# A change to a kernel

A Trainium2 kernel in raw Bass. Each change is traced through the code before it is run; then its result is given, and at the end why.

## The inputs

From the reference program:

~~~python
kernel_name = 'mk_gnn_preln_d4_gnn_r32_2cb539'
~~~

The reference program's inputs, by name, type and shape:

~~~text
x: float32 [3125, 128]
src: int32 [50000]
dst: int32 [50000]
edge_weight: float32 [50000]
L0_gnn_weight: float32 [128, 128]
L0_gnn_bias: float32 [128]
L1_gnn_Wl: float32 [128, 128]
L1_gnn_bl: float32 [128]
L1_gnn_Wr: float32 [128, 128]
L1_gnn_br: float32 [128]
L2_gnn_gat_W0: float32 [8, 128, 16]
L2_gnn_gat_a0_src: float32 [8, 16]
L2_gnn_gat_a0_dst: float32 [8, 16]
L2_gnn_gat_W1: float32 [8, 128, 128]
L2_gnn_gat_a1_src: float32 [8, 128]
L2_gnn_gat_a1_dst: float32 [8, 128]
L2_gnn_gcn_W0: float32 [128, 128]
L2_gnn_gcn_W1: float32 [128, 128]
L3_gnn_t: float32 [10, 128]
L3_gnn_init_weight: float32 [1, 128, 128]
L3_gnn_root_weight: float32 [1, 1, 128, 128]
L3_gnn_bias: float32 [1, 1, 1, 128]
~~~

## The kernel

This version passes the check below. Parts that the changes do not touch are left out, as marked.

~~~python
from contextlib import ExitStack
import concourse.bass as bass
from concourse import mybir
F32, BF16 = mybir.dt.float32, mybir.dt.bfloat16
I32, U32, I16 = mybir.dt.int32, mybir.dt.uint32, mybir.dt.int16
ALU = mybir.AluOpType
ACT = mybir.ActivationFunctionType
AX_X = mybir.AxisListType.X
P = 128
D = 128
N = 3125
NB = -(-N // P)
# ... lines 13 to 19 stand in the diff
BIG = 1e30
STEPS = 10
GUARD = 5000
class Lane:
    def __init__(self, sem):
# ... lines 25 to 33 left out
    def do(self, make, *waits):
        self.wait(*waits)
        self.count += 1
        self.ops.append(lambda e: make(e).then_inc(self.sem, 1))
        return (self.sem, self.count)
    def quiet(self, make, *waits):
        self.wait(*waits)
        self.ops.append(make)
    def last(self):
        return (self.sem, self.count)
    def chain(self, make, *waits):
        return self.do(make, self.last(), *waits)
class Landing:
    def __init__(self, sem):
        self.sem, self.count = sem, 0
    def dma(self, lane, make, *waits):
        lane.wait(*waits)
        self.count += 16
        lane.ops.append(lambda e: make(e).then_inc(self.sem, 16))
        return (self.sem, self.count)
    def last(self):
        return (self.sem, self.count) if self.count else None
class Serial:
# ... lines 57 to 102 left out
                put(lane, run)
    def close(self, lane):
        assert self.head(self.items) is lane
        turn = self.turns[id(lane)]
        lane.ops.append(lambda e: e.sem_inc(turn, 16))
# ... lines 108 to 114 stand in the diff
        WORDS = 53200
        CW = NB * NP // 2
        arena = ctx.enter_context(nc.sbuf_tensor("arena", [P, WORDS], F32))
        banks = ctx.enter_context(nc.psum_tensor("banks", [P, 8, 512], F32))
        def at(word, shape, dt=F32, parts=P):
# ... lines 120 to 122 left out
            w = n if dt in (F32, I32, U32) else -(-n // 2)
            assert word + w <= WORDS, (word, w)
            v = arena[0:parts, word:word + w]
# ... lines 126 to 132 left out
        class Space:
            def __init__(self, word, end=WORDS):
                self.word, self.end = word, end
            def get(self, shape, dt=F32, parts=P):
                n = 1
                for s in shape:
                    n *= s
                v = at(self.word, shape, dt, parts)
                self.word += n if dt in (F32, I32, U32) else -(-n // 2)
                assert self.word <= self.end, "the arena is full"
                return v
# ... lines 144 to 148 left out
        ctx.enter_context(nc.allow_non_contiguous_dma(reason="columns of single words, in small numbers"))
# ... lines 150 to 156 left out
        def barrier():
            for lane in lanes:
                for other in lanes:
                    if other.count:
                        lane.wait(other.last())
                for x in landings:
                    lane.wait(x.last())
        def dram(name, shape, dt=F32):
            return nc.dram_tensor(name, shape, dt).ap()
        h_table = dram("h_table", [NP, D])
        x_rows = dram("x_rows", [NP, D])
        h_rows = dram("h_rows", [NP, D])
        gat0_table = dram("gat0_table", [NP, D + H])
        gat1_table = dram("gat1_table", [NP, 2 * D + H])
        ed_table = [dram(f"ed_table{i}", [NP, H]) for i in range(2)]
        adj_rows = dram("adj_rows", [P, CW])
        dst_flat = dram("dst_flat", [1, NC * P + 2], I32)
        src_flat = dram("src_flat", [1, NC * P + 2], I32)
        weight_flat = dram("weight_flat", [1, NC * P + 2])
# ... lines 176 to 198 left out
                    deco(body)
        keep = Space(CW)
        wide = keep.get([3 * P])
        ident = wide[:, P:2 * P]
        identb = keep.get([P], BF16)
# ... lines 204 to 217 stand in the diff
        CF = at(0, [CW])
        ACC0 = at(keep_end, [NP])
        AGG = at(keep_end, [NP])
        odeg = at(keep_end + NP + NB * 3 * D // 2, [NB])
        ld = landing("ld")
# ... lines 223 to 225 left out
        ti = tmpi.get([WIN], I32)
        tq = tmpi.get([1], I32)
        tp = tmpi.get([1], I32)
        tpf = tmpi.get([1])
        pool.do(lambda e: e.memset(wide, 0.0))
        pool.chain(lambda e: e.affine_select(out=wide, in_=wide, compare_op=ALU.not_equal, fill=1.0, base=P,
                                             pattern=[[-1, 3 * P]], channel_multiplier=1))
        pool.do(lambda e: e.memset(ones, 1.0))
        pool.do(lambda e: e.memset(onesb, 1.0))
        pool.do(lambda e: e.iota(ti, [[1, WIN]], base=0, channel_multiplier=0))
        pool.do(lambda e: e.iota(tq, [[0, 1]], base=0, channel_multiplier=1))
        pool.do(lambda e: e.iota(tp, [[0, 1]], base=0, channel_multiplier=1))
# ... lines 238 to 254 stand in the diff
            pool.do(lambda e, v=raw[k][:, T - 1, :], x=fills[k]: e.memset(v, x))
        srcs = {"s": a["src"], "d": a["dst"], "w": a["edge_weight"]}
        tok = []
        for i, k in enumerate("sdw"):
            z = landing(f"edges_{k}")
# ... lines 260 to 269 left out
        for t in range(T):
            dve.do(lambda e, t=t: e.tensor_scalar(rf[:, t, :], df[:, t, :], df[:, t, 0:1], None, ALU.subtract), dve.last())
        tabs = dve.last()
        gtile = s0.get([2], I32)
        pool.do(lambda e: e.memset(gtile, GUARD))
        nr = NC - (T - 1) * P
        for i, (k, table) in enumerate((("s", src_flat), ("d", dst_flat), ("w", weight_flat))):
            flat = table[0:1, :]
            guard = gtile[0:1, 0:1] if k != "w" else gtile[0:1, 0:1].bitcast(F32)
            st.dma(sp, lambda e, k=k, flat=flat: e.dma_start(flat[:, 1:1 + (T - 1) * P * P].rearrange("o (t p e) -> (o p) t e", p=P, e=P), raw[k][:, 0:T - 1, :]), tok[i], pool.last())
            st.dma(sp, lambda e, k=k, flat=flat: e.dma_start(flat[:, 1 + (T - 1) * P * P:1 + NC * P].rearrange("o (p e) -> (o p) e", e=P), raw[k][0:nr, T - 1, :]))
            st.dma(sp, lambda e, flat=flat, guard=guard: e.dma_start(flat[:, 0:1], guard))
            st.dma(sp, lambda e, flat=flat, guard=guard: e.dma_start(flat[:, NC * P + 1:NC * P + 2], guard))
        prev = {}
        for i, (v, o) in enumerate(((sf, SRC), (rf, REL), (raw["w"], WT))):
            for t in range(T):
                n = min(P, NC - t * P)
                bk = (i * T + t) % 4
                tr = pe.do(lambda e, v=v, t=t, n=n, bk=bk: e.transpose(banks[:, bk, 0:n], v[0:n, t, :], ident[0:n, 0:n]),
                           tabs, tok[2], c0, prev.get(bk))
                prev[bk] = dve.do(lambda e, o=o, t=t, n=n, bk=bk: e.tensor_copy(o[:, t * P:t * P + n], banks[:, bk, 0:n]), tr)
        for t in range(T):
            n = min(P, NC - t * P)
            tr = pe.do(lambda e, t=t, n=n: e.matmul(banks[:, 4, t * P:t * P + n], df[0:n, t, 0:1].broadcast_to([n, P]),
# ... lines 294 to 306 stand in the diff
        dve.do(lambda e: e.memset(bad, 0.0))
        count_of(0, cmp[:, :, 1:P], lambda e: e.tensor_tensor(cmp[:, :, 1:P], df[:, :, 1:P], df[:, :, 0:P - 1], ALU.is_lt))
        count_of(1, cmp, lambda e: e.tensor_scalar(cmp, rf, float(WIN), None, ALU.is_ge))
        dve.chain(lambda e: e.tensor_tensor(step[:, 0:NC - 1], FB[:, 1:NC], FB[:, 0:NC - 1], ALU.subtract))
# ... lines 311 to 320 stand in the diff
            dve.wait(dve.last())
            stats, mv, rs = space.get([NB, 6]), space.get([NB, 2]), space.get([NB])
            for b in range(n):
                dve.do(lambda e, b=b: e.bn_stats(stats[:, b, :], X[:, b, :]), ready)
            t = dve.last()
# ... lines 326 to 331 left out
            for b in range(n):
                dve.do(lambda e, b=b: e.tensor_scalar(Y[:, b, :], X[:, b, :], mv[:, b, 0:1], rs[:, b:b + 1],
                                                      ALU.subtract, ALU.mult), t)
            return dve.chain(lambda e: e.tensor_scalar_max(Y, Y, 0.0))
        def load_x(X):
            z = dve.do(lambda e: e.memset(X[:, NB - 1, :], 0.0))
            f = N // P
            ld.dma(sp, lambda e: e.dma_start(X[:, 0:f, :], a["x"][0:f * P, :].rearrange("(b p) f -> p b f", p=P)), z)
            return ld.dma(sp, lambda e: e.dma_start(X[0:N - f * P, f, :], a["x"][f * P:N, :]))
        def first_norm():
            s1 = Space(keep_end)
            X, Hh = s1.get([NB, D]), s1.get([NB, D])
# ... lines 344 to 351 stand in the diff
        env = {}
        def firsts(lane, c0, n):
            env["tags"] = tag = env.get("tags", 0) + 1
            def op(e):
                regs = [e.alloc_register(f"first{tag}_{k}") for k in range(n)]
                e.reg_load(regs, FI[0:1, c0:c0 + n])
                for k, r in enumerate(regs):
                    env[(id(lane), c0 + k)] = e.snap(r, donate=True, min_val=0, max_val=N)
                env[(id(lane), "regs")] = regs
            lane.ops.append(op)
        def release(lane):
            def op(e):
                for r in env[(id(lane), "regs")]:
                    e.free_register(r)
            lane.ops.append(op)
        def window(lane, ap, c):
            v = env[(id(lane), c)]
            if len(ap.shape) == 3:
                return ap[:, :, bass.ds(v, WIN)]
            return ap[:, bass.ds(v, WIN)]
# ... lines 372 to 442 stand in the diff
        def groups(width=4):
            return [(b, min(width, NB - b)) for b in range(0, NB, width)]
        def load_row(z, v, row):
            return z.dma(sp, lambda e: e.dma_start(v, row.partition_broadcast(P)))
        def row_of(ap):
# ... lines 448 to 450 left out
        def layer0_nodes():
            s3 = Space(keep_end)
            s3.get([NP])
# ... lines 454 to 459 left out
            for g, (b0, n) in enumerate(groups()):
                bk = g % 4
                for b in range(b0, b0 + n):
                    m = pe.do(lambda e, b=b, b0=b0, bk=bk: e.matmul(
                        banks[:, bk, (b - b0) * D:(b - b0 + 1) * D], ACC0[:, b * P:(b + 1) * P], W0, start=True, stop=True),
                        wready, freed.get(g - 4))
                xs = X[:, b0:b0 + n, :]
                u = dve.do(lambda e, xs=xs, bk=bk, n=n: e.tensor_tensor(
                    xs, xs, banks[:, bk, 0:n * D].rearrange("p (b f) -> p b f", f=D), ALU.add), m, xready)
                freed[g] = u
            dve.chain(lambda e: e.tensor_tensor(X, X, B0.unsqueeze(1).broadcast_to([P, NB, D]), ALU.add))
# ... lines 471 to 473 left out
            barrier()
        def split3(src, parts, tmp, *waits):
            hi, mid, lo = parts
            dve.do(lambda e: e.tensor_copy(hi, src), *waits)
            dve.chain(lambda e: e.tensor_tensor(tmp, src, hi, ALU.subtract))
            dve.chain(lambda e: e.tensor_copy(mid, tmp))
            return dve.chain(lambda e: e.tensor_tensor(lo, tmp, mid, ALU.subtract))
        def layer1_sums():
            s4 = Space(keep_end)
            s4.get([NP])
# ... lines 484 to 494 left out
            CT = [s4.get([NH[0] * P], BF16) for _ in range(2)]
# ... lines 496 to 498 left out
            for half in range(2):
# ... lines 500 to 502 left out
                for db in range(NB):
                    k = it % 2
                    tb = 4 + 2 * k
                    for i in range(nh):
                        bank, col = tb + i // 8, (i % 8) * P
                        m = pe.do(lambda e, i=i, bank=bank, col=col, db=db, sb0=sb0: e.transpose(
                            banks[:, bank, :].bitcast(BF16)[:, col:col + P], C[:, sb0 + i, db * P:(db + 1) * P], identb),
                            bank_free.get(it - 2))
                    e1 = act.do(lambda e, k=k, tb=tb: e.activation(CT[k][:, 0:8 * P], banks[:, tb, :].bitcast(BF16), ACT.Copy),
# ... lines 512 to 514 left out
                    if it % 2 == 0:
                        dve.do(lambda e, b=it // 2: e.tensor_reduce(odeg[:, b:b + 1], C[:, b, :], AX_X, ALU.add))
# ... lines 517 to 539 left out
            barrier()
        def layer1_nodes():
            s5 = Space(keep_end + NP)
            X = s5.get([NB, D])
# ... lines 544 to 560 left out
            for g, (b0, n) in enumerate(groups()):
                k = g % 2
                hr = hl[k].dma(sp, lambda e, b0=b0, n=n, k=k: e.dma_start(Hl[k][:, 0:n, :], blocks(h_rows)[:, b0:b0 + n, :]), hl_free.get(g - 2))
                for i in range(n):
                    m = pe.do(lambda e, i=i, k=k: e.transpose(banks[:, 6 + k, i * P:(i + 1) * P], Hl[k][:, i, :], ident), hr, ht_free.get(g - 2))
                hl_free[g] = m
                hc = act.do(lambda e, k=k, n=n: e.activation(Ht[k][:, 0:n * P], banks[:, 6 + k, 0:n * P], ACT.Copy), m, ht_free.get(g - 2))
# ... lines 568 to 575 left out
                dve.do(lambda e, v=v, p2=p2, b0=b0, n=n: e.tensor_tensor(v, p2, rd[:, b0:b0 + n].unsqueeze(2).broadcast_to([P, n, D]), ALU.mult), dve.last(), m, t2_free)
                dve.chain(lambda e, v=v, p1=p1: e.tensor_tensor(v, v, p1, ALU.add))
                bank_free[g] = dve.last()
                dve.chain(lambda e, v=v, n=n: e.tensor_tensor(v, v, Bl.unsqueeze(1).broadcast_to([P, n, D]), ALU.add))
# ... lines 580 to 586 left out
                dve.chain(lambda e, v=v, b0=b0, n=n: e.tensor_tensor(v, v, nrm[:, b0:b0 + n].unsqueeze(2).broadcast_to([P, n, D]), ALU.mult))
                xs = X[:, b0:b0 + n, :]
                dve.chain(lambda e, v=v, xs=xs: e.tensor_tensor(xs, xs, v, ALU.add), xready)
                t2_free = dve.last()
            barrier()
            s6 = Space(keep_end)
            H2 = s6.get([NB, D])
            s6 = Space(keep_end + 2 * NP)
            layer_norm(X, H2, s6)
            st.dma(sp, lambda e: e.dma_start(blocks(x_rows), X), dve.last())
            barrier()
        RING = 40
        ACC = at(0, [H + 1, NP])
        SACC = at(keep_end, [NP], parts=H + 1)
        ring_at = (H + 1) * NP
        X1, X2 = at(ring_at, [NB, D]), at(ring_at + NP, [NB, D])
        node_at = keep_end + NP
        gat = [{k: a[f"L2_gnn_{v}"] for k, v in (("W", f"gat_W{i}"), ("src", f"gat_a{i}_src"), ("dst", f"gat_a{i}_dst"))}
               for i in range(2)]
        def scores(i, Hn, V, ES, space):
            K = D // H if i == 0 else D
            Wg, av, pr = (space.get([H, K]) for _ in range(3))
            Ht = [space.get([4 * D]) for _ in range(2)]
            w = ld2.dma(sp, lambda e: e.dma_start(Wg, gat[i]["W"].rearrange("h f k -> f h k")), dve.last(), pe.last())
            for j, k in enumerate(("src", "dst")):
                r = ld2.dma(sp, lambda e, k=k: e.dma_start(av.rearrange("p h k -> p (h k)"), gat[i][k].rearrange("h k -> (h k)").partition_broadcast(P)), dve.last())
                dve.do(lambda e: e.tensor_tensor(pr, Wg, av, ALU.mult), r, dve.last())
                dve.chain(lambda e, j=j: e.tensor_reduce(V[:, j * H:(j + 1) * H], pr, AX_X, ALU.add))
            vt = dve.last()
            hfree, bfree = {}, {}
            for g, (b0, n) in enumerate(groups()):
                k = g % 2
                for q in range(n):
                    m = pe.do(lambda e, q=q, k=k, b0=b0: e.transpose(banks[:, 6 + k, q * P:(q + 1) * P], Hn[:, b0 + q, :], ident), vt, hfree.get(g - 2))
                hc = act.do(lambda e, k=k, n=n: e.activation(Ht[k][:, 0:n * P], banks[:, 6 + k, 0:n * P], ACT.Copy), m, bfree.get(g - 2), vt)
# ... lines 622 to 626 left out
        def layer2_tables0():
            H2 = at(keep_end, [NB, D])
            space = Space(keep_end + NP)
# ... lines 630 to 632 left out
            st.dma(sp, lambda e: e.dma_start(blocks(gat0_table)[:, :, D:D + H], ES[:, :, 0:H]))
            st.dma(sp, lambda e: e.dma_start(blocks(ed_table[0]), ES[:, :, H:2 * H]))
            barrier()
        def layer2_edges(i):
            table, row = (gat0_table, D + H) if i == 0 else (gat1_table, 2 * D + H)
# ... lines 638 to 647 stand in the diff
            MF, MN = ([space.get([P], parts=64) for _ in range(R3)] for _ in range(2))
            Z = [space.get([64]) for _ in range(2)]
            ZT = [space.get([P], parts=64) for _ in range(R3)]
            FW = space.get([P], parts=64)
            ML = [space.get([P], parts=64) for _ in range(R4)]
# ... lines 653 to 676 stand in the diff
                T["dl", b] = dl[b % 2].dma(sp, lambda e, b=b, ap=ap: e.dma_start(DLI[b % 2], ap), get(("dlf", b - 2)))
            def s1(b):
# ... lines 679 to 695 stand in the diff
                    dve.do(lambda e: e.tensor_scalar(MF[k3], d[:, 1:P + 1], d[:, 0:1], -BIG, ALU.not_equal, ALU.mult), get(("m", b - R3)))
                    dve.do(lambda e: e.tensor_scalar(MN[k3], d[:, 1:P + 1], d[:, P + 1:P + 2], -BIG, ALU.not_equal, ALU.mult))
                    T["flags", b] = dve.chain(lambda e: e.tensor_scalar(EQ[k2], EQ[k2], -BIG, None, ALU.mult))
# ... lines 699 to 712 stand in the diff
                    T["z", b] = dve.do(lambda e: e.tensor_tensor(
                        z, banks[:, 1, 0:BC * H].rearrange("p (c h) -> p c h", h=H), G[:, s:s + BC, D:D + H], ALU.add),
                        T["edm", b], *[T["g", c] for c in range(c0, c0 + BC)], get(("zt", b - 2)))
                    T["zr", b] = dve.chain(lambda e: e.scalar_tensor_tensor(Z[k2], Z[k2], 0.2, Z[k2], ALU.mult, ALU.max))
                def turn_logits():
                    T["zt", b] = pe.do(lambda e: e.transpose(banks[0:64, 2, 0:P], Z[k2], ident), T["zr", b], get(("ztc", b - 1)))
                    T["ztc", b] = act.do(lambda e: e.activation(ZT[k3], banks[0:64, 2, 0:P], ACT.Copy), T["zt", b], get(("d", b - R3)), get(("bw", b - R3)))
                def scans():
                    dve.do(lambda e: e.tensor_tensor_scan(FW, EQ[k2][:, 0:P], ZT[k3], -BIG, ALU.add, ALU.max), T["ztc", b], T["flags", b], dve.last())
                    T["bw", b] = dve.do(lambda e: e.tensor_tensor_scan(ML[k4][:, ::-1], EQ[k2][:, P:0:-1], FW[:, ::-1], -BIG, ALU.add, ALU.max),
                                        dve.last(), get(("ex", b - R4 + 1)), get(("m", b - R4)))
                return [one_hot, turn, flags, expand, logits, turn_logits, scans]
            def s2(b):
                k4, k3, k2 = b % R4, b % R3, b % 2
                def exchange():
                    me = ML[k4]
                    pr = ML[(b - 1) % R4] if b else None
                    ne = ML[(b + 1) % R4] if b < NBATCH - 1 else None
# ... lines 731 to 738 left out
                def maxima():
                    o = banks[0:64, 3, 0:2]
                    dve.do(lambda e: e.scalar_tensor_tensor(MM, MF[k3], o[:, 0:1], ML[k4], ALU.add, ALU.max), T["ex", b], dve.last())
                    T["m", b] = dve.chain(lambda e: e.scalar_tensor_tensor(MM, MN[k3], o[:, 1:2], MM, ALU.add, ALU.max))
                    T["d", b] = dve.chain(lambda e: e.tensor_tensor(DF[k2], ZT[k3], MM, ALU.subtract), get(("p", b - 2)))
                def expo():
                    x = act.do(lambda e: e.activation(DF[k2], DF[k2], ACT.Exp), T["d", b])
                    T["p", b] = pe.do(lambda e: e.transpose(banks[:, 3, P:P + 64], DF[k2], ident[0:64, 0:64]), x, get(("a", b - 1)))
# ... lines 747 to 784 stand in the diff
                    rows_of(p)
                    gathers(p)
                steps = []
                if 1 <= p <= NBATCH:
                    steps2 = s2(p - 1)
                else:
                    steps2 = []
                steps1 = s1(p) if p < NBATCH else []
                steps = steps1 + steps2
                main = [chunk(p - 2, j) for j in range(BC)] if p >= 2 else []
                for j in range(max(len(steps), len(main))):
                    if j < len(main):
# ... lines 797 to 803 stand in the diff
                m = pe.do(lambda e, b=b: e.transpose(banks[:, 0, b * (H + 1):(b + 1) * (H + 1)], SACC[:, b * P:(b + 1) * P], ident[0:H + 1, 0:H + 1]))
            dve.do(lambda e: e.tensor_scalar_max(SV, banks[:, 0, 0:NB * (H + 1)].rearrange("p (b h) -> p b h", h=H + 1), 1e-16), m)
            return dve.chain(lambda e: e.reciprocal(SV, SV))
        def layer2_nodes0():
# ... lines 808 to 815 left out
            for g, (b0, n) in enumerate(groups()):
                k = g % 2
                for q in range(n):
                    b = b0 + q
                    for h in range(H):
                        pe.quiet(lambda e, b=b, q=q, h=h, k=k: e.matmul(
                            banks[:, 2 + k, q * D + h * K:q * D + (h + 1) * K], ACC[:, h, b * P:(b + 1) * P], Wg[:, h, :], start=True, stop=True), w, bfree.get(g - 2))
                    m = pe.do(lambda e, b=b, q=q, k=k: e.matmul(banks[:, 4 + k, q * D:(q + 1) * D], ACC[:, H, b * P:(b + 1) * P], Wc, start=True, stop=True))
                dve.do(lambda e, b0=b0, n=n, k=k: e.tensor_tensor(
                    X1[:, b0:b0 + n, :].rearrange("p b (h k) -> p b h k", h=H), banks[:, 2 + k, 0:n * D].rearrange("p (b h k) -> p b h k", h=H, k=K),
                    SV[:, b0:b0 + n, 0:H].unsqueeze(3).broadcast_to([P, n, H, K]), ALU.mult), m, dve.last())
                bfree[g] = dve.do(lambda e, b0=b0, n=n, k=k: e.tensor_tensor(
                    X2[:, b0:b0 + n, :], banks[:, 4 + k, 0:n * D].rearrange("p (b f) -> p b f", f=D),
                    SV[:, b0:b0 + n, H:H + 1].broadcast_to([P, n, D]), ALU.mult))
# ... lines 830 to 834 left out
            dve.chain(lambda e: e.scalar_tensor_tensor(X1, X1, 0.0, EX, ALU.max, ALU.add))
            barrier()
# ... lines 837 to 842 left out
            st.dma(sp, lambda e: e.dma_start(blocks(ed_table[1]), ES[:, :, H:2 * H]))
            barrier()
        def layer2_nodes1():
# ... lines 846 to 848 left out
            PR = [space.get([H, D]) for _ in range(2)]
# ... lines 850 to 856 left out
            for b in range(NB):
                k = b % 2
                for h in range(H):
                    pe.quiet(lambda e, b=b, h=h, k=k: e.matmul(
                        banks[:, 2 + 2 * k + h // 4, (h % 4) * D:(h % 4 + 1) * D], ACC[:, h, b * P:(b + 1) * P], Wg[:, h, :], start=True, stop=True), w, bfree.get(b - 2))
                m = pe.do(lambda e, b=b, k=k: e.matmul(banks[:, 6 + k, 0:D], ACC[:, H, b * P:(b + 1) * P], Wc, start=True, stop=True))
                dve.do(lambda e, b=b, k=k: e.tensor_tensor(
                    PR[k], banks[:, 2 + 2 * k:4 + 2 * k, :].rearrange("p a (h f) -> p (a h) f", f=D),
                    SV[:, b, 0:H].unsqueeze(2).broadcast_to([P, H, D]), ALU.mult), m, dve.last())
                bfree[b] = dve.do(lambda e, b=b, k=k: e.tensor_scalar(C2[:, b, :], banks[:, 6 + k, 0:D], SV[:, b, H:H + 1], 0.0, ALU.mult, ALU.max))
                dve.do(lambda e, b=b, k=k: e.tensor_reduce(X2[:, b, :], PR[k].rearrange("p h f -> p f h"), AX_X, ALU.add), dve.last())
            dve.chain(lambda e: e.tensor_tensor(X2, X2, C2, ALU.max))
            dve.chain(lambda e: e.tensor_tensor(X1, X1, X2, ALU.add), xr)
# ... lines 870 to 872 left out
            barrier()
        def layer3(diffusion):
            restored = landing("adj_restored")
            c_ready = restored.dma(act, lambda e: e.dma_start(CF, adj_rows)) if diffusion is None else None
            space = Space(tables_at)
            UU = [space.get([NB, 3 * D], BF16) for _ in range(2)]
            TB = space.get([STEPS, D])
            dinv, dinv2 = space.get([NB]), space.get([NB])
            R = 3
            HB = [space.get([D]) for _ in range(R)]
# ... lines 883 to 886 left out
            tr = ld2.dma(sp, lambda e: e.dma_start(tn, a["L3_gnn_t"].rearrange("k f -> f k")))
# ... lines 888 to 899 left out
            def windows():
# ... lines 901 to 911 left out
                for k in range(STEPS - 1, -1, -1):
                    new, old = UU[k % 2], UU[(k + 1) % 2]
                    for db in range(NB):
                        r, r2, bk = n % R, n % 2, n % 6
# ... lines 916 to 921 left out
                        if k < STEPS - 1:
                            acc = banks[:, bk, 0:3 * D]
# ... lines 924 to 950 left out
            barrier()
# ... lines 952 to 993 left out
        def serial(fill):
            barrier()
# ... lines 996 to 1001 left out
            barrier()
# ... lines 1003 to 1012 left out
        def scatter(s, table, cols, key, other, values, biggest=False):
# ... lines 1014 to 1070 left out
        def any_attention(i2):
            table, row = (gat0_table, D + H) if i2 == 0 else (gat1_table, 2 * D + H)
# ... lines 1073 to 1127 left out
        def regular():
# ... lines 1129 to 1138 left out
            barrier()
        def any_edges():
# ... lines 1141 to 1150 left out
            barrier()
# ... lines 1152 to 1178 left out
~~~

## The check

Each version is built for the chip and then run in the instruction-level simulator with its race detector on. The run must end, and the outputs must be finite and agree with the reference within bounds. A version can fail by a data race, a semaphore race, a deadlock, NaN or inf, wrong values, a read of memory that it has not written, or a refusal by the build. The simulator fills memory that was never written with NaN and refuses most reads of bytes that still belong to an earlier tile.

## Change 1, to the kernel above

~~~diff
--- before.py
+++ after.py
@@ -13,7 +13,7 @@
 NP = NB * P
 E = 50000
 NC = 392
-WIN = 32
+WIN = 16
 H = 8
 BC = 8
 NBATCH = NC // BC
@@ -108,7 +108,7 @@
         self.emit(self.items, lane, lambda l, op: l.ops.append(lambda e: op(e, None)))
         lane.ops.append(lambda e: e.wait_ge(turn, 16))
         lane.ops.append(lambda e: e.sem_clear(turn))
-def build(nc, a, out, stop=99, dbg=None, slow=None):
+def build(nc, a, out, *_):
     ctx = ExitStack()
     with ctx:
         sem = lambda name: ctx.enter_context(nc.semaphore(name))
@@ -204,14 +204,15 @@
         ones = keep.get([P])
         onesb = keep.get([2], BF16)
         iota_w = keep.get([WIN])
-        quad_row = keep.get([1])
-        quad_mask = keep.get([4])
+        win_row = keep.get([1])
+        slot_mask = keep.get([BC])
         tables_at = keep.word
         SRC = keep.get([NC], I32)
         REL = keep.get([NC])
         WT = keep.get([NC])
         FI = keep.get([NC], I32)
-        EDI = keep.get([NC // 4], I32)
+        SHARED = keep.get([NC])
+        EDI = keep.get([NBATCH], I32)
         FLAG = keep.get([1], I32)
         keep_end = keep.word
         C = at(0, [NB, NP], BF16)
@@ -238,17 +239,17 @@
         c0 = pool.last()
         dve.do(lambda e: e.tensor_copy(identb, ident), c0)
         dve.do(lambda e: e.tensor_copy(iota_w, ti))
-        dve.chain(lambda e: e.tensor_single_scalar(tq, tq, WIN - 1, ALU.bitwise_and))
-        dve.chain(lambda e: e.tensor_copy(quad_row, tq))
+        dve.chain(lambda e: e.tensor_single_scalar(tq, tq, BC - 1, ALU.bitwise_and))
+        dve.chain(lambda e: e.tensor_copy(win_row, tq))
         dve.chain(lambda e: e.tensor_copy(tpf, tp))
-        dve.chain(lambda e: e.tensor_tensor(tpf, tpf, quad_row, ALU.subtract))
-        dve.chain(lambda e: e.tensor_scalar(quad_mask, iota_w[:, 0:4], float(WIN), tpf, ALU.mult, ALU.is_equal))
+        dve.chain(lambda e: e.tensor_scalar(slot_mask, iota_w[:, 0:BC], win_row, None, ALU.is_equal))
+        dve.chain(lambda e: e.tensor_tensor(win_row, tpf, win_row, ALU.subtract))
+        dve.chain(lambda e: e.tensor_scalar_mul(win_row, win_row, 1.0 / BC))
         T = NC // P + 1
         s0 = Space(tmpi.word)
         raw = {k: s0.get([T, P], F32 if k == "w" else I32) for k in "sdw"}
         sf, df, rf = s0.get([T, P]), s0.get([T, P]), s0.get([T, P])
         FB = s0.get([NC])
-        dly = s0.get([1, P + 0])
         fills = {"s": N, "d": N, "w": 0.0}
         full = E // P
         for k in "sdw":
@@ -294,13 +295,14 @@
                                                     ident[0:n, 0:n], start=True, stop=True))
         dve.do(lambda e: e.tensor_copy(FB, banks[:, 4, 0:NC]), tr)
         dve.chain(lambda e: e.tensor_copy(FI, FB))
-        for j in range(4):
-            q = slice(32 * j, 32 * j + 32)
-            dve.do(lambda e, j=j, q=q: e.tensor_scalar(EDI[q, :], FB[q, j:NC:4], quad_row[q, :], None, ALU.add), dve.last())
+        picked = s0.get([NBATCH, BC])
+        ed_row = s0.get([NBATCH])
+        dve.do(lambda e: e.tensor_tensor(picked, FB.rearrange("p (b j) -> p b j", j=BC), slot_mask.unsqueeze(1).broadcast_to([P, NBATCH, BC]), ALU.mult))
+        dve.chain(lambda e: e.tensor_reduce(ed_row, picked, AX_X, ALU.add))
+        dve.chain(lambda e: e.tensor_scalar(EDI, ed_row, win_row, None, ALU.add))
         bad = s0.get([8])
         cmp = s0.get([T, P])
         step = s0.get([NC])
-        pair = s0.get([NC // 2])
         def count_of(k, v, make):
             dve.chain(make)
             dve.chain(lambda e, k=k, v=v: e.tensor_reduce(bad[:, k:k + 1], v, AX_X if len(v.shape) == 2 else mybir.AxisListType.XY, ALU.add))
@@ -311,10 +313,12 @@
         late = cmp.rearrange("p t e -> p (t e)")[:, 0:NC - 1]
         count_of(2, late, lambda e: e.tensor_tensor(late, REL[:, 0:NC - 1], step[:, 0:NC - 1], ALU.is_gt))
         count_of(3, late, lambda e: e.tensor_scalar(late, step[:, 0:NC - 1], 0.0, None, ALU.is_le))
-        dve.chain(lambda e: e.tensor_tensor(pair, REL[:, 1:NC:2], step[:, 0:NC:2], ALU.add))
-        count_of(4, pair, lambda e: e.tensor_scalar(pair, pair, float(WIN), None, ALU.is_ge))
-        dve.chain(lambda e: e.tensor_reduce(bad[:, 5:6], bad[:, 0:5], AX_X, ALU.add))
-        m = pe.do(lambda e: e.matmul(banks[:, 5, 0:1], ones, bad[:, 5:6], start=True, stop=True), dve.last())
+        count_of(4, late, lambda e: e.tensor_scalar(late, step[:, 0:NC - 1], float(WIN), None, ALU.is_gt))
+        dve.chain(lambda e: e.tensor_scalar(bad[:, 5:6], FB[:, 0:1], 0.0, None, ALU.not_equal))
+        dve.chain(lambda e: e.tensor_reduce(bad[:, 7:8], bad[:, 0:7], AX_X, ALU.add))
+        dve.do(lambda e: e.memset(SHARED, 0.0))
+        dve.chain(lambda e: e.tensor_tensor(SHARED[:, 0:NC - 1], REL[:, 0:NC - 1], step[:, 0:NC - 1], ALU.is_equal))
+        m = pe.do(lambda e: e.matmul(banks[:, 5, 0:1], ones, bad[:, 7:8], start=True, stop=True), dve.last())
         dve.do(lambda e: e.tensor_copy(FLAG, banks[:, 5, 0:1]), m)
         barrier()
         def layer_norm(X, Y, space, n=NB, ready=None):
@@ -344,8 +348,6 @@
             ready = load_x(X)
             done = layer_norm(X, Hh, s1, ready=ready)
             st.dma(sp, lambda e: e.dma_start(blocks(h_table), Hh), done)
-            pool.do(lambda e: e.memset(CF[:, 0:CW // 2], 0.0))
-            act_zero = dve.do(lambda e: e.memset(CF[:, CW // 2:CW], 0.0))
             barrier()
         first_norm()
         gl = [landing(f"g{i}") for i in range(40)]
@@ -372,71 +374,65 @@
         def layer0_edges():
             s2 = Space(keep_end)
             s2.get([NP])
-            RG = 8
-            G = s2.get([RG, D])
-            S = s2.get([RG, WIN])
-            RO = 2
-            OHS = s2.get([RO, NP], BF16)
-            OHD = s2.get([RO, WIN], BF16)
-            columns = s2.get([NP], I16)
-            SRCF = s2.get([NC])
-            pair_rel = s2.get([NC])
-            dve.do(lambda e: e.memset(ACC0, 0.0))
-            pool.do(lambda e: e.iota(columns, [[1, NP]], base=0, channel_multiplier=0))
-            dve.do(lambda e: e.tensor_copy(SRCF, SRC))
-            fi2 = s2.get([NC])
-            dve.do(lambda e: e.tensor_copy(fi2, FI))
-            dve.do(lambda e: e.tensor_tensor(pair_rel, REL, fi2, ALU.add), dve.last())
-            dve.chain(lambda e: e.tensor_tensor(pair_rel.rearrange("p (g j) -> p g j", j=2), pair_rel.rearrange("p (g j) -> p g j", j=2),
-                                                fi2[:, 0:NC:2].unsqueeze(2).broadcast_to([P, NC // 2, 2]), ALU.subtract))
-            barrier()
-            mm0, mmc = {}, {}
-            acc_done, adj_done = {}, {}
-            for c in range(NC):
+            R, RX = 16, 8
+            CC = NB * WIN
+            CS = CC + NB
+            SH = s2.get([4, NB + 1])
+            G = s2.get([R, D])
+            S = s2.get([R, WIN + 1])
+            BY_LO = s2.get([RX, P], BF16)
+            BY_HI_D = s2.get([RX, CC + 28], BF16)
+            columns = s2.get([CC], I16)
+            LO, HI, KEY = s2.get([NC]), s2.get([NC]), s2.get([NC])
+            WS = s2.get([NC])
+            LOI, HII = (v.bitcast(I32) for v in (WS, KEY))
+            dve.do(lambda e: e.memset(ACC0[:, N + 1:NP], 0.0))
+            dve.do(lambda e: e.memset(C[:, :, N + 1:NP], 0.0))
+            pool.do(lambda e: e.iota(columns, [[1, CC]], base=0, channel_multiplier=0))
+            dve.do(lambda e: e.tensor_single_scalar(LOI, SRC, P - 1, ALU.bitwise_and))
+            dve.do(lambda e: e.tensor_single_scalar(HII, SRC, 7, ALU.logical_shift_right))
+            dve.chain(lambda e: e.tensor_copy(LO, LOI))
+            dve.do(lambda e: e.tensor_copy(HI, HII))
+            dve.chain(lambda e: e.scalar_tensor_tensor(KEY, HI, float(WIN), REL, ALU.mult, ALU.add))
+            dve.chain(lambda e: e.tensor_tensor(WS, WT, SHARED, ALU.mult))
+            barrier()
+            T = {}
+            get = T.get
+            def chunk(c):
+                k, kx, bk = c % R, c % RX, c % 8
+                g = gl[k].dma(pool, lambda e: e.indirect_dma_start(
+                    G[:, k, :], None, h_table, bass.IndirectOffsetOnAxis(ap=SRC[:, c:c + 1].bitcast(U32), axis=0)), get(("free", c - R)))
                 if c % 8 == 0:
-                    if c:
-                        release(dve)
-                    firsts(dve, c, 8)
-                k, o = c % RG, c % RO
-                g = gl[k].dma(pool, lambda e, c=c, k=k: e.indirect_dma_start(
-                    G[:, k, :], None, h_table, bass.IndirectOffsetOnAxis(ap=SRC[:, c:c + 1].bitcast(U32), axis=0)),
-                    mm0.get(c - RG))
-                a1 = dve.do(lambda e, c=c, o=o: e.tensor_scalar(OHS[:, o, :], columns, SRCF[:, c:c + 1], None, ALU.is_equal),
-                            mmc.get(c - RO))
-                a2 = dve.do(lambda e, c=c, o=o: e.tensor_scalar(OHD[:, o, :], iota_w, pair_rel[:, c:c + 1], None, ALU.is_equal))
-                a3 = dve.do(lambda e, c=c, k=k: e.tensor_scalar(S[:, k, :], iota_w, REL[:, c:c + 1], WT[:, c:c + 1],
-                                                                ALU.is_equal, ALU.mult), mm0.get(c - RG))
-                j = (c // 2) % 2
-                pc = banks[:, 2 * j:2 * j + 2, :].rearrange("p k (b w) -> p (k b) w", w=WIN)
-                last = c % 2 == 1
-                for b in range(NB):
-                    def op(e, b=b, o=o, pc=pc, first=c % 2 == 0, last=last):
-                        return e.matmul(pc[:, b, :], OHS[:, o, b * P:(b + 1) * P], OHD[:, o, :],
-                                        start=first and b in (0, 512 // WIN), stop=last, skip_group_check=True)
-                    if b == NB - 1:
-                        mmc[c] = pe.do(op, a2)
-                    else:
-                        pe.quiet(op, a2, adj_done.get(c // 2 - 2))
-                pw = banks[:, 4 + c % 2, 0:WIN]
-                mm0[c] = pe.do(lambda e, k=k, pw=pw: e.matmul(pw, G[:, k, :], S[:, k, :], start=True, stop=True),
-                               g, a3, acc_done.get(c - 2))
-                def add0(c):
-                    pw = banks[:, 4 + c % 2, 0:WIN]
-                    acc_done[c] = dve.do(lambda e, c=c, pw=pw: e.tensor_tensor(
-                        window(dve, ACC0, c), window(dve, ACC0, c), pw, ALU.add), acc_done.get(c - 1), mm0[c])
-                def addc(c):
-                    j = (c // 2) % 2
-                    pc = banks[:, 2 * j:2 * j + 2, :].rearrange("p k (b w) -> p (k b) w", w=WIN)[:, 0:NB, :]
-                    adj_done[c // 2] = dve.do(lambda e, c=c, pc=pc: e.tensor_tensor(
-                        window(dve, C, c - 1), window(dve, C, c - 1), pc, ALU.add), adj_done.get(c // 2 - 1), mmc[c])
-                if c % 8 != 0:
-                    add0(c - 1)
-                if c % 2 == 0 and c % 8 != 0:
-                    addc(c - 1)
-                if c % 8 == 7:
-                    add0(c)
-                    addc(c)
-            release(dve)
+                    dve.do(lambda e: e.tensor_copy(S[:, k:k + 8, 0], WS[:, c:c + 8]), get(("free", c + 7 - R)))
+                dve.do(lambda e: e.tensor_scalar(BY_LO[:, kx, :], columns[:, 0:P], LO[:, c:c + 1], None, ALU.is_equal), get(("free", c - RX)))
+                dve.do(lambda e: e.tensor_scalar(BY_HI_D[:, kx, CC:CC + NB], columns[:, 0:NB], HI[:, c:c + 1], SHARED[:, c:c + 1], ALU.is_equal, ALU.mult))
+                x = dve.do(lambda e: e.tensor_scalar(BY_HI_D[:, kx, 0:CC], columns, KEY[:, c:c + 1], None, ALU.is_equal))
+                w = dve.do(lambda e: e.tensor_scalar(S[:, k, 1:WIN + 1], iota_w, REL[:, c:c + 1], WT[:, c:c + 1], ALU.is_equal, ALU.mult))
+                pe.quiet(lambda e: e.matmul(banks[:, bk, 0:CC + NB], BY_LO[:, kx, :], BY_HI_D[:, kx, 0:CC + NB], start=True, stop=True, skip_group_check=True),
+                         x, get(("acc", c - 8)))
+                T["free", c] = pe.do(lambda e: e.matmul(banks[:, bk, CS:CS + WIN + 1], G[:, k, :], S[:, k, :], start=False, stop=True, skip_group_check=True), g, w)
+            def store(c):
+                bk = c % 8
+                if c:
+                    dve.do(lambda e: e.tensor_tensor(banks[:, bk, 0:CC:WIN], banks[:, bk, 0:CC:WIN], SH[:, (c - 1) % 4, 0:NB], ALU.add),
+                           T["free", c], T["kept", c - 1])
+                    T["shared", c] = dve.do(lambda e: e.tensor_tensor(
+                        banks[:, bk, CS + 1:CS + 2], banks[:, bk, CS + 1:CS + 2], SH[:, (c - 1) % 4, NB:NB + 1], ALU.add))
+                T["kept", c] = act.do(lambda e: e.activation(SH[:, c % 4, :], banks[:, bk, CC:CS + 1], ACT.Copy), T["free", c], get(("shared", c - 3)))
+                T["adj", c] = act.do(lambda e: e.activation(window(act, C, c), banks[:, bk, 0:CC].rearrange("p (b w) -> p b w", w=WIN), ACT.Copy),
+                                     get(("shared", c)), get(("adj", c - 1)))
+                T["acc", c] = act.do(lambda e: e.activation(window(act, ACC0, c), banks[:, bk, CS + 1:CS + 1 + WIN], ACT.Copy), get(("acc", c - 1)))
+            lag = 2
+            for c in range(NC + lag):
+                if c < NC:
+                    chunk(c)
+                if c >= lag:
+                    if (c - lag) % 8 == 0:
+                        if c > lag:
+                            release(act)
+                        firsts(act, c - lag, 8)
+                    store(c - lag)
+            release(act)
             barrier()
             adj_saved = landing("adj_saved")
             adj_saved.dma(act, lambda e: e.dma_start(adj_rows, CF))
@@ -638,10 +634,10 @@
             space = Space(node_at)
             G = at(ring_at, [RING, row])
             R4, R3, RS = 4, 3, 4
-            OH = [space.get([BC, WIN]) for _ in range(R4)]
-            OT = [space.get([2 * P]) for _ in range(2)]
-            EDR = [space.get([2, H]) for _ in range(R4)]
-            BD = [space.get([2, 4, H]) for _ in range(2)]
+            OH = [space.get([WIN + 1, BC]) for _ in range(R4)]
+            OT = [space.get([P]) for _ in range(2)]
+            EDR = [space.get([H]) for _ in range(R4)]
+            BD = [space.get([BC, H]) for _ in range(2)]
             DLI = [space.get([P + 2], I32, 64) for _ in range(2)]
             DLF = [space.get([P + 2], parts=64) for _ in range(2)]
             EQ = [space.get([P + 1], parts=64) for _ in range(2)]
@@ -653,24 +649,25 @@
             MM = space.get([P], parts=64)
             DF = [space.get([P], parts=64) for _ in range(2)]
             A = [space.get([BC, H + 1]) for _ in range(R3)]
-            S = [space.get([H + 1, WIN]) for _ in range(RS)]
-            dve.do(lambda e: e.memset(ACC, 0.0))
-            dve.do(lambda e: e.memset(SACC, 0.0))
+            S = [space.get([H + 1, WIN + 1]) for _ in range(RS)]
+            SH = [space.get([H + 1]) for _ in range(4)]
+            SHW = [space.get([1], parts=H + 1) for _ in range(4)]
+            PS = 160
+            dve.do(lambda e: e.memset(ACC[:, :, N + 1:NP], 0.0))
+            dve.do(lambda e: e.memset(SACC[:, N + 1:NP], 0.0))
             zero = dve.last()
             dl = [landing(f"dl{i}_{k}") for k in range(2)]
             edl = [landing(f"ed{i}_{k}") for k in range(2 * R4)]
             T = {}
             get = T.get
             def gathers(b):
-                for g in range(2):
-                    q = 2 * b + g
-                    T["ed", q] = edl[q % (2 * R4)].dma(pool, lambda e, q=q, b=b, g=g: e.indirect_dma_start(
-                        EDR[b % R4][:, g, :], None, ed_table[i], bass.IndirectOffsetOnAxis(ap=EDI[:, q:q + 1].bitcast(U32), axis=0)),
-                        get(("bd", b - R4)))
-                    for c in range(4 * q, 4 * q + 4):
-                        T["g", c] = gl[c % RING].dma(pool, lambda e, c=c: e.indirect_dma_start(
-                            G[:, c % RING, :], None, table, bass.IndirectOffsetOnAxis(ap=SRC[:, c:c + 1].bitcast(U32), axis=0)),
-                            get(("mm", c - RING)), zero if c == 0 else None)
+                T["ed", b] = edl[b % (2 * R4)].dma(pool, lambda e: e.indirect_dma_start(
+                    EDR[b % R4], None, ed_table[i], bass.IndirectOffsetOnAxis(ap=EDI[:, b:b + 1].bitcast(U32), axis=0)),
+                    get(("bd", b - R4)))
+                for c in range(BC * b, BC * b + BC):
+                    T["g", c] = gl[c % RING].dma(pool, lambda e, c=c: e.indirect_dma_start(
+                        G[:, c % RING, :], None, table, bass.IndirectOffsetOnAxis(ap=SRC[:, c:c + 1].bitcast(U32), axis=0)),
+                        get(("mm", c - RING)))
             def rows_of(b):
                 src = dst_flat[0, b * BC * P:b * BC * P + 1]
                 ap = bass.AP(tensor=dst_flat.tensor, offset=b * BC * P, ap=[[P, BC], [0, H], [1, P + 2]])
@@ -679,17 +676,16 @@
                 k4, k3, k2 = b % R4, b % R3, b % 2
                 c0 = b * BC
                 def one_hot():
+                    dve.do(lambda e: e.tensor_copy(OH[k4][:, WIN, :], SHARED[:, c0:c0 + BC]),
+                           get(("mm", c0 + BC - 1 - R4 * BC)), get(("sm", c0 + BC - 1 - R4 * BC)), get(("tr", b - R4)))
                     T["oh", b] = dve.do(lambda e: e.tensor_tensor(
-                        OH[k4], iota_w.unsqueeze(1).broadcast_to([P, BC, WIN]),
-                        REL[:, c0:c0 + BC].unsqueeze(2).broadcast_to([P, BC, WIN]), ALU.is_equal),
-                        get(("mm", c0 + BC - 1 - R4 * BC)), get(("sm", c0 + BC - 1 - R4 * BC)), get(("tr", b - R4)))
+                        OH[k4][:, 0:WIN, :], iota_w.unsqueeze(2).broadcast_to([P, WIN, BC]),
+                        REL[:, c0:c0 + BC].unsqueeze(1).broadcast_to([P, WIN, BC]), ALU.is_equal))
                     T["dlf", b] = dve.do(lambda e: e.tensor_copy(DLF[k2], DLI[k2]), T["dl", b], get(("flags", b - 2)))
                 def turn():
-                    for g in range(2):
-                        T["tr", b] = pe.do(lambda e, g=g: e.transpose(
-                            banks[:, 0, g * P:(g + 1) * P], OH[k4][:, 4 * g:4 * g + 4, :].rearrange("p c w -> p (c w)"), ident),
-                            T["oh", b], get(("ot", b - 1)))
-                    T["ot", b] = act.do(lambda e: e.activation(OT[k2], banks[:, 0, 0:2 * P], ACT.Copy), T["tr", b], get(("edm", b - 2)))
+                    T["tr", b] = pe.do(lambda e: e.transpose(banks[:, 0, 0:P], OH[k4][:, 0:WIN, :].rearrange("p w c -> p (w c)"), ident),
+                                       T["oh", b], get(("ot", b - 1)))
+                    T["ot", b] = act.do(lambda e: e.activation(OT[k2], banks[:, 0, 0:P], ACT.Copy), T["tr", b], get(("edm", b - 2)))
                 def flags():
                     d = DLF[k2]
                     dve.do(lambda e: e.tensor_tensor(EQ[k2], d[:, 0:P + 1], d[:, 1:P + 2], ALU.not_equal), T["dlf", b], get(("bw", b - 2)))
@@ -699,14 +695,10 @@
                     T["aw", b] = dve.do(lambda e: e.tensor_copy(A[k3][:, :, H], WT[:, c0:c0 + BC]), get(("sg", c0 + BC - 1 - R3 * BC)), get(("sm", c0 + BC - 1 - R3 * BC)))
                 def expand():
                     T["bd", b] = dve.do(lambda e: e.tensor_tensor(
-                        BD[k2], EDR[k4].unsqueeze(2).broadcast_to([P, 2, 4, H]),
-                        quad_mask.unsqueeze(1).unsqueeze(3).broadcast_to([P, 2, 4, H]), ALU.mult),
-                        T["ed", 2 * b], T["ed", 2 * b + 1], get(("edm", b - 2)))
-                    for g in range(2):
-                        T["edm", b] = pe.do(lambda e, g=g: e.matmul(
-                            banks[:, 1, g * 4 * H:(g + 1) * 4 * H], OT[k2][:, g * P:(g + 1) * P],
-                            BD[k2][:, g, :, :].rearrange("p j h -> p (j h)"), start=True, stop=True),
-                            T["ot", b], T["bd", b], get(("z", b - 1)))
+                        BD[k2], EDR[k4].unsqueeze(1).broadcast_to([P, BC, H]), slot_mask.unsqueeze(2).broadcast_to([P, BC, H]), ALU.mult),
+                        T["ed", b], get(("edm", b - 2)))
+                    T["edm", b] = pe.do(lambda e: e.matmul(banks[:, 1, 0:BC * H], OT[k2], BD[k2].rearrange("p j h -> p (j h)"), start=True, stop=True),
+                                        T["ot", b], T["bd", b], get(("z", b - 1)))
                 def logits():
                     s = c0 % RING
                     z = Z[k2].rearrange("p (c h) -> p c h", h=H)
@@ -747,38 +739,44 @@
                     T["a", b] = act.do(lambda e: e.activation(A[k3][:, :, 0:H], banks[:, 3, P:P + 64].rearrange("p (c h) -> p c h", h=H), ACT.Copy),
                                        T["p", b], get(("sg", b * BC + BC - 1 - R3 * BC)), get(("sm", b * BC + BC - 1 - R3 * BC)))
                 return [exchange, maxima, expo]
-            def add_sums(c):
-                pv = banks[:, 4 + c % 2, 0:(H + 1) * WIN].rearrange("p (h w) -> p h w", w=WIN)
-                ps = banks[0:H + 1, 6 + c % 2, 0:WIN]
-                T["acc", c] = dve.do(lambda e: e.tensor_tensor(window(dve, ACC, c), window(dve, ACC, c), pv, ALU.add),
-                                     get(("acc", c - 1)), T["mm", c], zero)
-                T["sacc", c] = dve.do(lambda e: e.tensor_tensor(window(dve, SACC, c), window(dve, SACC, c), ps, ALU.add),
-                                      get(("sacc", c - 1)), T["sm", c])
+            def store(c):
+                bk = 4 + c % 4
+                pv = banks[:, bk, 0:(H + 1) * (WIN + 1)].rearrange("p (h w) -> p h w", w=WIN + 1)
+                if c:
+                    dve.do(lambda e: e.tensor_tensor(pv[:, :, 0], pv[:, :, 0], SH[(c - 1) % 4], ALU.add), T["sm", c], T["kept", c - 1])
+                    T["shared", c] = dve.do(lambda e: e.tensor_tensor(
+                        banks[0:H + 1, bk, PS:PS + 1], banks[0:H + 1, bk, PS:PS + 1], SHW[(c - 1) % 4], ALU.add))
+                act.do(lambda e: e.activation(SH[c % 4], pv[:, :, WIN], ACT.Copy), T["sm", c], get(("shared", c - 3)))
+                T["kept", c] = act.do(lambda e: e.activation(SHW[c % 4], banks[0:H + 1, bk, PS + WIN:PS + WIN + 1], ACT.Copy))
+                T["acc", c] = act.do(lambda e: e.activation(window(act, ACC, c), pv[:, :, 0:WIN], ACT.Copy),
+                                     get(("shared", c)), get(("acc", c - 1)), zero)
+                T["sacc", c] = act.do(lambda e: e.activation(window(act, SACC, c), banks[0:H + 1, bk, PS:PS + WIN], ACT.Copy), get(("sacc", c - 1)))
             def chunk(b, j):
                 c = b * BC + j
                 k4, k3, ks = b % R4, b % R3, c % RS
+                pv = banks[:, 4 + c % 4, 0:(H + 1) * (WIN + 1)]
+                cut = H * (WIN + 1)
                 def op():
+                    T["sg", c] = dve.do(lambda e: e.tensor_tensor(
+                        S[ks], OH[k4][:, :, j].unsqueeze(1).broadcast_to([P, H + 1, WIN + 1]),
+                        A[k3][:, j, :].unsqueeze(2).broadcast_to([P, H + 1, WIN + 1]), ALU.mult),
+                        T["a", b], T["aw", b], T["oh", b], get(("mm", c - RS)))
+                    sv = S[ks].rearrange("p h w -> p (h w)")
+                    g = G[:, c % RING, :]
+                    waits = (T["sg", c], T["g", c], get(("sacc", c - 4)))
+                    if i == 0:
+                        T["mm", c] = pe.do(lambda e: e.matmul(pv, g[:, 0:D], sv, start=True, stop=True, skip_group_check=True), *waits)
+                    else:
+                        pe.quiet(lambda e: e.matmul(pv[:, 0:cut], g[:, 0:D], sv[:, 0:cut], start=True, stop=True, skip_group_check=True), *waits)
+                        T["mm", c] = pe.do(lambda e: e.matmul(pv[:, cut:], g[:, D + H:], sv[:, cut:], start=False, stop=True, skip_group_check=True))
+                    T["sm", c] = pe.do(lambda e: e.matmul(banks[0:H + 1, 4 + c % 4, PS:PS + WIN + 1], A[k3][:, j, :], OH[k4][:, :, j],
+                                                          start=False, stop=True, skip_group_check=True))
+                    if c:
+                        store(c - 1)
                     if j == 0:
                         if b:
-                            release(dve)
-                        firsts(dve, c, BC)
-                    T["sg", c] = dve.do(lambda e: e.tensor_tensor(
-                        S[ks], OH[k4][:, j, :].unsqueeze(1).broadcast_to([P, H + 1, WIN]),
-                        A[k3][:, j, :].unsqueeze(2).broadcast_to([P, H + 1, WIN]), ALU.mult),
-                        T["a", b], T["aw", b], T["oh", b], get(("mm", c - RS)))
-                    pv = banks[:, 4 + c % 2, 0:(H + 1) * WIN]
-                    sv = S[ks].rearrange("p h w -> p (h w)")
-                    g = G[:, c % RING, :]
-                    if i == 0:
-                        T["mm", c] = pe.do(lambda e: e.matmul(pv, g[:, 0:D], sv, start=True, stop=True), T["sg", c], T["g", c], get(("acc", c - 2)))
-                    else:
-                        pe.do(lambda e: e.matmul(pv[:, 0:H * WIN], g[:, 0:D], sv[:, 0:H * WIN], start=True, stop=True), T["sg", c], T["g", c], get(("acc", c - 2)))
-                        T["mm", c] = pe.do(lambda e: e.matmul(pv[:, H * WIN:], g[:, D + H:], sv[:, H * WIN:], start=True, stop=True))
-                    T["sm", c] = pe.do(lambda e: e.matmul(banks[0:H + 1, 6 + c % 2, 0:WIN], A[k3][:, j, :], OH[k4][:, j, :], start=True, stop=True), get(("sacc", c - 2)))
-                    if j:
-                        add_sums(c - 1)
-                    if j == BC - 1:
-                        add_sums(c)
+                            release(act)
+                        firsts(act, c, BC)
                 return op
             for p in range(NBATCH + 2):
                 if p < NBATCH:
@@ -797,7 +795,8 @@
                         main[j]()
                     if j < len(steps):
                         steps[j]()
-            release(dve)
+            store(NC - 1)
+            release(act)
             barrier()
         def weight_sums(space, SV):
             for b in range(NB):
~~~

### Trace

**Step 1. Inventory, in diff order.**
- `WIN` goes 32 to 16. `build` drops unused parameters.
- `win_row`, `slot_mask` [8], `SHARED` [392] and `EDI` [49] replace the quad tables.
- Setup chain on `tq`, `tpf`, `win_row`; `dly` goes.
- `picked`/`ed_row` build `EDI`; `pair` goes.
- Counts 4, 5 and 7 of `bad` change; `SHARED` is filled.
- `first_norm` loses the zeroing of `CF`.
- `layer0_edges` is rewritten: all 8 banks, rings `G`/`S` of 16, `BY_*` of 8, `SH` of 4; ACT stores windows.
- Layer 2: `OH` [17, 8], single `OT`, `EDR`, `BD`; `SH`, `SHW`; one gather for `ed`; `store` on ACT, banks 4 to 7.
- Tail: `store(NC - 1)`, `release(act)`.

**Step 2. Space.** After CW = 40000: 384+64+128+1+16+1+8 = 602, then five tables of 392, 49 and 1 = 2010. `keep_end` = 42612. Layer 0 starts at 45812 and adds 104+2048+272+512+1712+200+1568 = 6416, giving 52228. In bytes that is 208912 against 212800: 3888 bytes free. Layer 2 takes 4910 words from 45812, ending at 50722. `G` ends at 28800+40·264 = 39360, below the tables.

**Step 3. Setup chain.** Does `win_row` change before `slot_mask` reads it? `slot_mask` is made by a chain, and the next chain waits for it. Partition p gets mask p&7 and row (p−(p&7))/8 = p>>3. `picked` reads `FB` without a wait of its own, but `dve.chain(... tensor_copy(FI, FB))` ahead of it already held the queue on the `FB` write. `EDI[p,b]` = FB[8b+(p&7)] + (p>>3), at most 3125+15 = 3140, below 3200.

**Step 4. Regularity flag and padding.** NC·128 = 50176, so chunk 390 has 80 real edges and 48 pads with dst 3125; chunk 391 is all pads. `FB[391]` = 3125 and its pads have REL 0. The pads of chunk 390 have REL equal to step 390, so `SHARED` is 1 and weight is 0. `bad[:, 6]` is 0 by memset before `bad[:, 0:7]` is summed. Step ≤ 16, step > 0, REL ≤ step, REL < 16 and FB[0] = 0 together make the windows cover columns 0 through 3140. Mean degree 16 spreads 128 edges over about 8 nodes, and input failing a count raises `FLAG`.

**Step 5. Does removing the zeroing leave unwritten columns?** The windows overwrite instead of add. The last is 3125..3140, and the tails are zeroed by `memset(ACC0[:, N + 1:NP], 0.0)` and the same for `C`, before a barrier. Columns 0..3125 are covered when the flag is clear. The fallback's initialisation is left out.

**Step 6. Layer 0 tables.** `LOI` aliases `WS`, `HII` aliases `KEY`. `chain(tensor_copy(LO, LOI))` waits for both integer ops; `HI` is copied; the next chain waits for that before overwriting `KEY`, and another chain writes `WS`. KEY is at most 24·16+15 = 399, inside `columns` of 400.

**Step 7. PSUM groups, layer 0.** The first matmul, start=True, writes columns 0..424 and clears the bank's bits. The second, start=False, writes 425..441, where the bits are clear, so it overwrites. The Trainium skill's PSUM page states this per-column rule. Both fit 512. Each bank is reused after `acc, c-8`; ACT's count then includes `adj` and `kept`, and `shared` was waited on by `adj`.

**Step 8. Rings by hand.** c=0: no waits. c=8: `BY_LO` slot 0 waits `free,0`; the `S` column copy to slots 8..15 has no earlier user. c=16: the copy to slots 0..7 waits `free,7`; the gather waits `free,0`. Middle c=200: slot 8 waits `free,184`, bank 0 waits `acc,192`, already emitted with lag 2. Last: store(391) at c=393 with registers 384..391. `SH[c%4]` is rewritten after `shared, c-3`, whose input was `SH[(c-4)%4]`.

**Step 9. Values carried over.** `SH` copies columns 400..425: 25 adjacency sums and the weighted sum from `S[...,0]`. The next chunk adds the 25 at 0,16,...,384 and the last at 426. That is column 0 of its window. Positive steps mean no node spans three chunks. ACT's window c+1 comes after window c through `adj, c` and `acc, c`, so the corrected value stays.

**Step 10. Do ACT and DVE meet in one bank?** `kept,c` waits `T["free", c], get(("shared", c - 3))`. The DVE add on the same bank waits `T["free", c], T["kept", c - 1]`. Neither waits for the other. Their columns are disjoint: ACT reads 400..425, DVE touches 0..384 by 16 and 426. So no byte races. The same-bank, same-quadrant pair remains unordered; the Trainium skill's PSUM page says silicon raises a collision for disjoint columns too. This stays open as a risk: a detector at bank granularity would stop here, one at element granularity would not.

**Step 11. Layer 2 expansion.** `OH[:, 0:WIN, :]` is a contiguous 128 columns ordered w·8+c, matching partition p = 8·row+slot of `EDR` and `slot_mask`. The product with `BD` picks the right row and slot. The overwrite of `OH` waits `mm`, `sm`, `tr` of batch b−4; `one_hot`'s second op follows in the same queue.

**Step 12. Layer 2 banks.** `pv` is 9·17 = 153 columns, `ps` is 160..176. For i=1 `cut` is 136; its second matmul and `sm` use start=False on cleared bits. Bank reuse waits `sacc, c-4`, the last ACT op of that chunk. All reads of the bank by DVE are behind it through `shared`. `SH`/`SHW` turn as in step 8. Here ACT reads 16,33,...,152 while DVE may write 0,17,...,136: again disjoint, interleaved, unordered. This is the same open point, sharper if ranges are rounded to their bounds.

**Step 13. Removed waits and registers.** The gather no longer waits `zero`; `ACC` ends at word 28800 where `G` begins, so nothing overlaps. `acc` waits `zero` before ACT writes. At j=0, `store(c-1)` precedes `release(act)` and `firsts`, so chunk 7's value is used before freeing; c=391 is stored after the loop. Every wait names a token already emitted, so no cycle forms.

**Step 14. Operand legality.** DVE adds take one PSUM and one SBUF input, with fp32 output. ACT reads PSUM and writes SBUF. GpSimd gathers do not touch PSUM.

**Step 15. Weighing.** Values, coverage, space and rings close. The riskiest access is ACT's `kept` read beside DVE's add in one bank: no line orders them, and only disjoint columns keep them from overlapping. The forecast is a pass, with an unordered bank conflict as the main alternative.

Verdict before the run: it passes the check (chance of passing: 64 in 100).

### Result

The version failed with a data race.

~~~text
PsumBankConflict: PSUM bank conflict (core 0): DVE READ(banks) and the earlier Activation READ(banks) both use PSUM bank 1, partitions 0-31, and nothing orders them: the earlier instruction is Activation instruction #5 and engine DVE is only synchronized with Activation instructions through #2.
Prior Instruction I-1954 : ACT Activation wait:S[pe]>=19 out=[dt.float32@arena_set+45838:[[53200, 128], [1, 26]]] in=[dt.float32@banks_set+912:[[4096, 128], [1, 26]], 0, 1, 0] func=ActivationFunctionType.Copy  update:S[act]++1
Current Instruction I-31702 : DVE TensorTensor wait:S[act]>=2 out=[dt.float32@banks_set+512:[[4096, 128], [16, 25]]] in=[dt.float32@banks_set+512:[[4096, 128], [16, 25]], dt.float32@arena_set+45812:[[53200, 128], [1, 25]]] op=AluOpType.add  update:S[dve]++1
~~~

## Trying a fix

Steps 10 and 12 found this. DVE's add on bank 1 (`banks_set+512`) is synchronized with Activation only through #2, while `kept` (+912) is #5. `kept` must wait for its own chunk's `shared`, since DVE already waits on the previous `kept`; layer 2 likewise.

~~~diff
--- before.py
+++ after.py
@@ -419,5 +419,5 @@
                     T["shared", c] = dve.do(lambda e: e.tensor_tensor(
                         banks[:, bk, CS + 1:CS + 2], banks[:, bk, CS + 1:CS + 2], SH[:, (c - 1) % 4, NB:NB + 1], ALU.add))
-                T["kept", c] = act.do(lambda e: e.activation(SH[:, c % 4, :], banks[:, bk, CC:CS + 1], ACT.Copy), T["free", c], get(("shared", c - 3)))
+                T["kept", c] = act.do(lambda e: e.activation(SH[:, c % 4, :], banks[:, bk, CC:CS + 1], ACT.Copy), T["free", c], get(("shared", c)))
                 T["adj", c] = act.do(lambda e: e.activation(window(act, C, c), banks[:, bk, 0:CC].rearrange("p (b w) -> p b w", w=WIN), ACT.Copy),
                                      get(("shared", c)), get(("adj", c - 1)))
@@ -747,5 +747,5 @@
                     T["shared", c] = dve.do(lambda e: e.tensor_tensor(
                         banks[0:H + 1, bk, PS:PS + 1], banks[0:H + 1, bk, PS:PS + 1], SHW[(c - 1) % 4], ALU.add))
-                act.do(lambda e: e.activation(SH[c % 4], pv[:, :, WIN], ACT.Copy), T["sm", c], get(("shared", c - 3)))
+                act.do(lambda e: e.activation(SH[c % 4], pv[:, :, WIN], ACT.Copy), T["sm", c], get(("shared", c)))
                 T["kept", c] = act.do(lambda e: e.activation(SHW[c % 4], banks[0:H + 1, bk, PS + WIN:PS + WIN + 1], ACT.Copy))
                 T["acc", c] = act.do(lambda e: e.activation(window(act, ACC, c), pv[:, :, 0:WIN], ACT.Copy),
~~~

Every ACT read of a chunk's bank now follows both DVE adds there, in both layers. The later `shared` count also covers `shared, c-3`, so reuse of `SH` and `SHW` stays ordered. The new chain, `kept, c-1` to `shared, c` to `kept, c`, only runs forward and cannot close a cycle. No space or register count moves. What remains is a second fault hidden behind the first, in the layer 2 rewrite or the left-out lines. Chance of passing: 82 in 100.

The patched version passed the check.

The run confirms that the kernel passes the check with a wait on `shared, c` in layer 0's `kept` and in layer 2's copy to `SH`, which stands ahead of `kept` in ACT's queue. It does not show that the layer 2 hunk was needed, since no run had the layer 0 hunk without it, and the patched version was not run on a chip. The word "must" in the try was too strong: DVE's adds waiting on a `kept, c` emitted ahead of them would order the pair too. The patch cures the fault. It gives up the overlap of the carry copy with its own chunk's adds; `adj` and layer 2's `acc` keep waits on `shared` that queue order now makes redundant.

## Why change 1 failed

The deciding rule comes from the message, which reports two reads as a conflict, and the Trainium skill's PSUM page agrees: the collision unit is bank × 32-partition quadrant. Before the change VectorE alone took the sums out of these banks.

A chip would be harmed when the accesses overlap in time: by that page, status 1004 and mostly wrong data in the colliding reads; a write that collides only with a read landed intact (not run).

The trace in hindsight. Step 10 found the exact pair and wrote "Neither waits for the other". It then left the pair open, supposing that a detector at element granularity might pass it. Step 12 did the same for layer 2, and step 15 forecast a pass because "only disjoint columns keep them from overlapping".

The unchecked assumption was that disjoint columns could be enough, although the skill page cited in step 10 already says that they collide. Step 10 had already searched for a wait and found none; applying that page's rule to the pair would have settled the verdict.

The layer 2 pair named in step 12 has the same missing order, and the patched version orders it too. The recounted totals hold: 602, 2010, 6416, 52228 and 4910 words, and 3888 bytes free.

To carry over. When a change makes two of TensorE, ScalarE and VectorE work on one PSUM bank, look for an order, by a direct wait or through others, between every two accesses of different engines to the same bank and quadrant, reads included. Disjoint columns do not close the question.
